# A change to a kernel

A Trainium2 kernel in Tile for eight cores. Each change is traced through the code before it is run; then its result is given, and at the end why.

## The inputs

From the reference program:

~~~python
kernel_name = 'mk_flamingo_gated_d1_seqx_r8_1472a2'
~~~

The reference program's inputs, by name, type and shape, before any split over the cores:

~~~text
x: bfloat16 [4, 256, 256]
ctx_2048: bfloat16 [4, 1601, 256]
g_xattn: bfloat16 [1]
g_ffn: bfloat16 [1]
L0_xattn_Wq: bfloat16 [256, 256]
L0_xattn_bq: bfloat16 [256]
L0_xattn_Wkv: bfloat16 [256, 512]
L0_xattn_bkv: bfloat16 [512]
L0_xattn_Wp: bfloat16 [256, 256]
L0_xattn_bp: bfloat16 [256]
L0_ffn_router_w: bfloat16 [64, 256]
L0_ffn_gate_up_proj: bfloat16 [64, 128, 256]
L0_ffn_down_proj: bfloat16 [64, 256, 64]
L0_ffn_shared_gate_w: bfloat16 [64, 256]
L0_ffn_shared_up_w: bfloat16 [64, 256]
L0_ffn_shared_down_w: bfloat16 [256, 64]
L0_ffn_shared_expert_gate_w: bfloat16 [1, 256]
~~~

## The kernel

This version passes the check below.

~~~python
import math
import concourse.bass as bass
import concourse.tile as tile
from concourse import mybir
f32 = mybir.dt.float32
bf16 = mybir.dt.bfloat16
f16 = mybir.dt.float16
ALU = mybir.AluOpType
ACT = mybir.ActivationFunctionType
AX = mybir.AxisListType
PSUM = bass.MemoryType.PSUM
RG = [list(range(8))]
NCH = 51
QB = 256
NQB = 4
MAGIC = 12582912.0
LN255 = math.log(255.0)
PAD = -30000.0
AXES = ("core_a", "core_b", "hbm")
def input_shard_spec():
    return {
        "L0_ffn_gate_up_proj": (AXES, None, None),
        "L0_ffn_down_proj": (AXES, None, None),
    }
def kernel(tc, ins, outs):
    nc = tc.nc
    ET = mybir.EngineType
    from contextlib import ExitStack
    with ExitStack() as es:
        cp = es.enter_context(tc.tile_pool(name="const", bufs=1))
        wk = es.enter_context(tc.tile_pool(name="work", bufs=2))
        pp = es.enter_context(tc.tile_pool(name="ps", bufs=1, space=PSUM))
        with tc.manual_schedule(engines={ET.PE, ET.Activation, ET.DVE, ET.Pool}):
            body(tc, nc, ins, outs, cp, wk, pp)
def body(tc, nc, ins, outs, cp, wk, pp):
    out = outs[0][:, :, :].flatten_outer_dims()
    x = ins["x"][:, :, :].flatten_outer_dims()
    ctx = ins["ctx_2048"][:, :, :].flatten_outer_dims()
    def ps2(shape=(128, 1024), dt=f32):
        return pp.tile(list(shape), dt, tag="mx", name="mx", bufs=2)
    def ps1(shape=(128, 512), dt=f32):
        return pp.tile(list(shape), dt, tag="st", name="st", bufs=3)
    def psa(shape=(128, 512), dt=f32):
        return pp.tile(list(shape), dt, tag="acc", name="acc", bufs=1)
    pid = nc.sync.partition_id()
    wqkv = cp.tile([128, 2, 768], bf16, name="wqkv")
    nc.scalar.dma_start(out=wqkv[:, :, 256:768], in_=ins["L0_xattn_Wkv"][:, :].rearrange("(k p) n -> p k n", p=128))
    bkv = cp.tile([128, 512], bf16, name="bkv")
    nc.vector.memset(bkv[:], 0.0)
    nc.scalar.dma_start(out=bkv[0:1, :], in_=ins["L0_xattn_bkv"][:].unsqueeze(0))
    nc.scalar.dma_start(out=wqkv[:, :, 0:256], in_=ins["L0_xattn_Wq"][:, :].rearrange("(k p) n -> p k n", p=128))
    bqb = cp.tile([128, 256], bf16, name="bqb")
    nc.scalar.dma_start(out=bqb[:], in_=ins["L0_xattn_bq"][:].unsqueeze(0).to_broadcast([128, 256]))
    xt = cp.tile([128, 256], bf16, name="xt")
    nc.sync.dma_start(out=xt[:], in_=x[bass.ds(pid * 128, 128), :])
    cxl = wk.tile([128, 7, 256], bf16, tag="c35", name="cxl", bufs=2)
    cmain = ctx[0:6144, :].rearrange("(i r) f -> r i f", i=6)
    nc.sync.dma_start(out=cxl[:, 6, :], in_=ctx[bass.ds(pid * 19 + 6143, 128), :])
    nc.sync.dma_start(out=cxl[:, 0:2, :], in_=cmain[bass.ds(pid * 128, 128), 0:2, :])
    nc.sync.dma_start(out=cxl[:, 2:6, :], in_=cmain[bass.ds(pid * 128, 128), 2:6, :])
    gts = cp.tile([128, 2, 1], bf16, name="gts")
    nc.sync.dma_start(out=gts[:, 0, :], in_=ins["g_xattn"][:].unsqueeze(0).to_broadcast([128, 1]))
    nc.sync.dma_start(out=gts[:, 1, :], in_=ins["g_ffn"][:].unsqueeze(0).to_broadcast([128, 1]))
    gun = cp.tile([128, 8, 256], bf16, name="gun")
    nc.sync.dma_start(out=gun[:], in_=ins["L0_ffn_gate_up_proj"][:, :, :].rearrange("e n f -> n e f"))
    dn = cp.tile([128, 2, 8, 64], bf16, name="dn")
    for k in range(2):
        nc.sync.dma_start(out=dn[:, k], in_=ins["L0_ffn_down_proj"][:, k * 128:(k + 1) * 128, :].rearrange("e p i -> p e i"))
    wp = cp.tile([32, 8, 256], bf16, name="wp")
    nc.sync.dma_start(out=wp[:], in_=ins["L0_xattn_Wp"][:, :].rearrange("(r p) f -> p r f", p=32))
    bp = cp.tile([1, 256], bf16, name="bp")
    nc.sync.dma_start(out=bp[:], in_=ins["L0_xattn_bp"][:].unsqueeze(0))
    rwn = cp.tile([65, 256], bf16, name="rwn")
    nc.sync.dma_start(out=rwn[0:64, :], in_=ins["L0_ffn_router_w"][:, :])
    nc.sync.dma_start(out=rwn[64:65, :], in_=ins["L0_ffn_shared_expert_gate_w"][:, :])
    sgun = cp.tile([128, 256], bf16, name="sgun")
    nc.sync.dma_start(out=sgun[0:64, :], in_=ins["L0_ffn_shared_gate_w"][:, :])
    nc.sync.dma_start(out=sgun[64:128, :], in_=ins["L0_ffn_shared_up_w"][:, :])
    sdn = cp.tile([128, 2, 64], bf16, name="sdn")
    nc.sync.dma_start(out=sdn[:], in_=ins["L0_ffn_shared_down_w"][:, :].rearrange("(k p) i -> p k i", p=128))
    xm = cp.tile([128, NQB, 256], bf16, name="xm")
    xmv = x.rearrange("(q s) f -> s q f", q=NQB)
    for j in range(4):
        nc.sync.dma_start(out=xm[32 * j:32 * j + 32], in_=xmv[bass.ds(pid * 32, 32), :, :])
    identf = cp.tile([128, 128], f32, name="identf")
    nc.gpsimd.memset(identf[:], 1.0)
    nc.gpsimd.affine_select(out=identf[:], in_=identf[:], compare_op=ALU.is_equal, fill=0.0, base=0, pattern=[[-1, 128]], channel_multiplier=1)
    identb = cp.tile([128, 128], bf16, name="identb")
    nc.gpsimd.tensor_copy(identb[:], identf[:])
    identh = cp.tile([128, 128], f16, name="identh")
    nc.gpsimd.tensor_copy(identh[:], identf[:])
    onesb = cp.tile([128, 128], bf16, name="onesb")
    nc.gpsimd.memset(onesb[:], 1.0)
    chalf = cp.tile([128, 1], f32, name="chalf")
    nc.gpsimd.memset(chalf[:], -0.5)
    cmagic = cp.tile([128, 1], f32, name="cmagic")
    nc.gpsimd.memset(cmagic[:], MAGIC)
    cnmagic = cp.tile([128, 1], f32, name="cnmagic")
    nc.gpsimd.memset(cnmagic[:], -MAGIC)
    onesh = cp.tile([128, 32], f16, name="onesh")
    nc.gpsimd.memset(onesh[:], 1.0)
    c1024 = cp.tile([128, 128], f16, name="c1024")
    nc.gpsimd.memset(c1024[:], 1024.0)
    qaug = cp.tile([128, 8, 2, 4, 32], f16, name="qaug")
    kaug = cp.tile([128, 2, NCH, 32], f16, name="kaug")
    padm = cp.tile([128, 2], f32, name="padm")
    def late_constants():
        nc.gpsimd.memset(qaug[:], 0.0)
        nc.gpsimd.memset(qaug[:, :, :, :, 18:19], 1.0)
        nc.gpsimd.memset(kaug[:], 0.0)
        nc.gpsimd.memset(kaug[:, :, :, 16:18], 1.0)
        nc.gpsimd.memset(padm[:], 0.0)
        nc.gpsimd.affine_select(out=padm[:, 0:1], in_=padm[:, 0:1], compare_op=ALU.is_ge, fill=PAD, base=-1, pattern=[[0, 1]], channel_multiplier=1)
        nc.gpsimd.affine_select(out=padm[:, 1:2], in_=padm[:, 1:2], compare_op=ALU.is_ge, fill=PAD, base=-14, pattern=[[0, 1]], channel_multiplier=1)
        nc.gpsimd.affine_select(out=padm[:, 1:2], in_=padm[:, 1:2], compare_op=ALU.is_ge, fill=PAD, base=18, pattern=[[0, 1]], channel_multiplier=-1)
        for h in range(2):
            nc.gpsimd.tensor_copy(kaug[:, h, 48, 18:19], padm[:, 0:1])
            nc.gpsimd.tensor_copy(kaug[:, h, 50, 18:19], padm[:, 1:2])
    sel = cp.tile([64, 2, 18], f32, name="sel")
    sel4 = cp.tile([128, 32], bf16, name="sel4")
    def selectors():
        nc.gpsimd.memset(sel[:], 0.0)
        nc.gpsimd.memset(sel[0:1, :, 16:17], 1.0)
        for h in range(2):
            nc.gpsimd.tensor_copy(sel[32:64, h, 0:16], identf[32:64, 32 + 16 * h:32 + 16 * h + 16])
        for j in range(4):
            rows = slice(32 * j, 32 * j + 32)
            nc.gpsimd.tensor_copy(sel4[rows, :], identf[rows, 32 * j:32 * j + 32])
    ksend = wk.tile([128, 8, 8, 32], f16, tag="c4", name="ksend", bufs=4)
    vsend = cp.tile([128, 8, 7, 32], f32, name="vsend")
    xT = cp.tile([128, 2, 128], bf16, name="xT")
    cxT = wk.tile([128, 7, 2, 128], bf16, tag="c35", name="cxT", bufs=2)
    s6 = cp.tile([128, 6], f32, name="s6")
    mv = cp.tile([128, 2], f32, name="mv")
    ve = cp.tile([128, 1], f32, name="ve")
    rs4 = cp.tile([128, 1], f32, name="rs4")
    bq4 = cp.tile([128, 256], f32, name="bq4")
    def ctx_tr(c0, c1, eng):
        pt = ps1((128, 4, 2, 128), bf16)
        for c in range(c0, c1):
            for k in range(2):
                nc.tensor.transpose(pt[:, c - c0, k, :], cxl[:, c, k * 128:(k + 1) * 128], identb[:])
        f = nc.scalar.copy if eng == 0 else nc.vector.tensor_copy
        f(cxT[:, c0:c1], pt[:, 0:c1 - c0])
    def kv_proj(dst, c):
        nc.tensor.matmul(dst, lhsT=onesb[:], rhs=bkv[:], start=True, stop=False)
        for k in range(2):
            nc.tensor.matmul(dst, lhsT=cxT[:, c, k, :], rhs=wqkv[:, k, 256:768], start=False, stop=(k == 1))
    def quant(dst, src, g0, n):
        sh = [128, n, 16]
        sc = wk.tile(sh, f32, name=f"qs{n}")
        rc = wk.tile(sh, f32, name=f"qr{n}")
        t1 = wk.tile(sh + [16], f32, name=f"qt{n}")
        s4 = src.rearrange("p n (g d) -> p n g d", d=16)
        nc.vector.tensor_reduce(out=sc[:], in_=s4, axis=AX.X, op=ALU.max, apply_absolute_value=True)
        nc.vector.tensor_scalar(out=sc[:], in0=sc[:], scalar1=1.0 / 127.0, scalar2=1e-8, op0=ALU.mult, op1=ALU.max)
        nc.vector.reciprocal(rc[:], sc[:])
        nc.vector.tensor_tensor(out=t1[:], in0=s4, in1=rc[:].unsqueeze(3).to_broadcast(sh + [16]), op=ALU.mult)
        fl = t1[:].rearrange("p n g d -> p (n g d)")
        nc.scalar.activation(fl, fl, ACT.Identity, bias=cmagic[:])
        yield
        nc.vector.tensor_scalar(out=fl, in0=fl, scalar1=MAGIC - 127.0, scalar2=MAGIC + 127.0, op0=ALU.max, op1=ALU.min)
        for i in range(n):
            nc.vector.scalar_tensor_tensor(
                out=ksend[:, :, g0 + i, :].rearrange("p s (h d) -> p s h d", h=2),
                in0=t1[:, i].rearrange("p (s h) d -> p s h d", h=2), scalar=-MAGIC,
                in1=sc[:, i].rearrange("p (s h) -> p s h", h=2).unsqueeze(3).to_broadcast([128, 8, 2, 16]),
                op0=ALU.add, op1=ALU.mult)
        yield
    nc.vector.bn_stats(s6[:], xt[:])
    nc.vector.bn_aggr(mv[:], s6[:])
    nc.vector.tensor_scalar(out=ve[:], in0=mv[:, 1:2], scalar1=1e-5, scalar2=None, op0=ALU.add)
    nc.gpsimd.tensor_tensor(out=rs4[:], in0=ve[:], in1=chalf[:], op=ALU.pow)
    nc.gpsimd.tensor_scalar(out=rs4[:], in0=rs4[:], scalar1=-0.25, scalar2=0.0, op0=ALU.mult, op1=ALU.add)
    nc.gpsimd.tensor_scalar(out=bq4[:], in0=bqb[:], scalar1=0.25, scalar2=0.0, op0=ALU.mult, op1=ALU.add)
    late_constants()
    def kvpair(cs):
        t = ps2((128, 2, 512))
        for n, c in enumerate(cs):
            kv_proj(t[:, n, :], c)
        return t
    def vout(t, n, c):
        nc.scalar.copy(vsend[:, :, c, :], t[:, n, 256:512].rearrange("p (s m) -> p s m", s=8))
    pt = ps1((128, 4, 2, 128), bf16)
    for k in range(2):
        nc.tensor.transpose(pt[:, 1, k, :], xt[:, k * 128:(k + 1) * 128], identb[:])
    for k in range(2):
        nc.tensor.transpose(pt[:, 0, k, :], cxl[:, 6, k * 128:(k + 1) * 128], identb[:])
    nc.scalar.copy(xT[:], pt[:, 1])
    nc.scalar.copy(cxT[:, 6], pt[:, 0])
    ctx_tr(0, 2, 0)
    ctx_tr(2, 6, 1)
    pcs = psa()
    for k in range(2):
        nc.tensor.matmul(pcs[:, 0:256], lhsT=onesb[:], rhs=wqkv[:, k, 0:256], start=(k == 0), stop=(k == 1))
    csb = cp.tile([128, 256], f32, name="csb")
    nc.scalar.copy(csb[:], pcs[:, 0:256])
    tD = ps2((128, 2, 512))
    for k in range(2):
        nc.tensor.matmul(tD[:, 1, 0:256], lhsT=xT[:, k, :], rhs=wqkv[:, k, 0:256], start=(k == 0), stop=(k == 1))
    kv_proj(tD[:, 0, :], 6)
    kq = cp.tile([128, 2, 256], f32, name="kq")
    nc.vector.scalar_tensor_tensor(out=kq[:, 1, :], in0=csb[:], scalar=mv[:, 0:1], in1=tD[:, 1, 0:256], op0=ALU.mult, op1=ALU.subtract)
    nc.vector.scalar_tensor_tensor(out=kq[:, 1, :], in0=kq[:, 1, :], scalar=rs4[:], in1=bq4[:], op0=ALU.mult, op1=ALU.add)
    nc.scalar.copy(kq[:, 0, :], tD[:, 0, 0:256])
    vout(tD, 0, 6)
    qD = quant(None, kq[:], 6, 2)
    tA = kvpair((0, 1))
    next(qD)
    qA = quant(None, tA[:, :, 0:256], 0, 2)
    next(qA)
    next(qD)
    vout(tA, 0, 0)
    vout(tA, 1, 1)
    tB = kvpair((2, 3))
    qB = quant(None, tB[:, :, 0:256], 2, 2)
    next(qB)
    next(qA)
    vout(tB, 0, 2)
    vout(tB, 1, 3)
    tC = kvpair((4, 5))
    qC = quant(None, tC[:, :, 0:256], 4, 2)
    next(qC)
    next(qB)
    next(qC)
    vout(tC, 0, 4)
    vout(tC, 1, 5)
    recvk = wk.tile([128, 8, 256], f16, tag="c4", name="recvk", bufs=4)
    recvv = cp.tile([128, 8, 224], f32, name="recvv")
    with tc.collective(replica_groups=RG, shared_outs=[recvk[:]], sems=1) as cc:
        inc = cc.remote_dma_broadcast_einops(recvk[:], ksend[:].rearrange("p s c n -> p (s c n)"), remote_sem=cc.sems[0], rearrange="R p (S t) -> S p R t")
        cc.wait_inc(cc.sems[0], inc, acquire=[recvk[:]])
    with tc.collective(replica_groups=RG, shared_outs=[recvv[:]], sems=1) as cc:
        inc = cc.remote_dma_broadcast_einops(recvv[:], vsend[:].rearrange("p s c n -> p (s c n)"), remote_sem=cc.sems[0], rearrange="R p (S t) -> S p R t")
        cc.wait_inc(cc.sems[0], inc, acquire=[recvv[:]])
    selectors()
    rk = recvk[:].rearrange("p r (c h d) -> p r c h d", c=8, h=2)
    KT = [cp.tile([128, 1920], f16, name=f"KT{h}") for h in range(2)]
    QT1 = [cp.tile([128, 1024], f16, name=f"QT1_{h}") for h in range(2)]
    QT2 = [cp.tile([128, 1024], f16, name=f"QT2_{h}") for h in range(2)]
    def k_copy(h, eng, i0, i1):
        for i in range(i0, i1):
            eng(kaug[:, h, 8 * i:8 * i + 8, 0:16], rk[:, :, i, h, :])
    def k_rest(h, eng):
        for c, r in ((48, 0), (49, 7), (50, 6)):
            eng(kaug[:, h, c, 0:16], rk[:, r, 6, h, :])
    def k_tr(h, b, eng):
        pt = ps1((128, 4, 128), f16)
        for i in range(4):
            c = (b * 4 + i) * 4
            nc.tensor.transpose(pt[:, i, :], kaug[:, h, c:c + 4, :].rearrange("p c n -> p (c n)"), identh[:])
        eng(KT[h][:, b * 512:(b + 1) * 512], pt[:].rearrange("p i n -> p (i n)"))
    def k_tr_rest(h, eng):
        pt = ps1((32, 3, 128), f16)
        for i in range(3):
            nc.tensor.transpose(pt[:, i, :], kaug[:, h, 48 + i, :], identh[:])
        eng(KT[h][0:32, 1536:1920], pt[:].rearrange("p i n -> p (i n)"))
    def q_copy(h, eng):
        for rep in range(4):
            eng(qaug[:, :, h, rep, 0:16], rk[:, :, 7, h, :])
    def qtr(dst, t, h):
        nc.tensor.transpose(dst, qaug[:, t, h, :, :].rearrange("p r c -> p (r c)"), identh[:])
    def q_tr(h, t0, n, eng):
        pt = ps1((128, 512), f16)
        for t in range(n):
            qtr(pt[:, t * 128:(t + 1) * 128], t0 + t, h)
        eng(QT1[h][:, t0 * 128:(t0 + n) * 128], pt[:, 0:n * 128])
    V, S, G = nc.vector.tensor_copy, nc.scalar.copy, nc.gpsimd.tensor_copy
    q_copy(0, V)
    k_copy(0, V, 0, 6)
    k_rest(0, S)
    q_tr(0, 0, 2, S)
    k_tr(0, 0, V)
    k_tr(0, 1, S)
    k_tr(0, 2, S)
    k_tr_rest(0, S)
    q_copy(1, S)
    k_copy(1, G, 0, 6)
    k_rest(1, G)
    pmax = cp.tile([128, 2, 8, 8], f32, name="pmax")
    nm = cp.tile([128, 2, 8], f32, name="nm")
    vi = cp.tile([128, NCH, 32], f16, name="vi")
    svb = cp.tile([128, 32], f32, name="svb")
    corr = cp.tile([128, 32], f32, name="corr")
    units = [(t, 2, h) for t in (0, 2, 4) for h in range(2)] + [(t, 1, h) for t in (6, 7) for h in range(2)]
    def p1_steps(t0, nt, h):
        lt = lambda j, t: QT1[h][32 * j:32 * j + 32, t * 128:(t + 1) * 128]
        kt = lambda j, a, b: KT[h][32 * j:32 * j + 32, a:b]
        ts = slice(t0, t0 + nt)
        def full(t, g):
            def f():
                two = ps2()
                j0, blk = 2 * (g % 2), g // 2
                for q in range(2):
                    nc.tensor.matmul(two[:, q * 512:(q + 1) * 512], lhsT=lt(j0 + q, t), rhs=kt(j0 + q, blk * 512, (blk + 1) * 512), start=True, stop=True)
                nc.vector.tensor_reduce(out=pmax[:, h, t, g:g + 1], in_=two[:], axis=AX.X, op=ALU.max)
            return f
        def rest():
            two = ps2((128, 2, 512))
            for i in range(nt):
                nc.tensor.matmul(two[:, i, 0:275], lhsT=lt(0, t0 + i), rhs=kt(0, 1536, 1811), start=True, stop=True)
            nc.vector.tensor_reduce(out=pmax[:, h, ts, 6], in_=two[:, 0:nt, 0:275], axis=AX.X, op=ALU.max)
            nc.vector.tensor_reduce(out=nm[:, h, ts], in_=pmax[:, h, ts, 0:7], axis=AX.X, op=ALU.max, negate=True)
            nb4 = nm[:, h, ts].unsqueeze(2).to_broadcast([128, nt, 4])
            nc.vector.tensor_scalar(out=qaug[:, ts, h, :, 16], in0=nb4, scalar1=LN255, scalar2=None, op0=ALU.add)
            nc.vector.scalar_tensor_tensor(out=qaug[:, ts, h, :, 17], in0=nb4, scalar=LN255, in1=qaug[:, ts, h, :, 16], op0=ALU.add, op1=ALU.subtract)
        return [(full(t0 + g // 6, g % 6), 1.131, g % 2) for g in range(6 * nt)] + [(rest, 1.3 if nt == 2 else 0.9, 0)]
    def qt2(t0, nt, h):
        pt = ps1((128, 256), f16)
        for i in range(nt):
            qtr(pt[:, i * 128:(i + 1) * 128], t0 + i, h)
        nc.scalar.copy(QT2[h][:, t0 * 128:(t0 + nt) * 128], pt[:, 0:nt * 128])
    def p2_groups(nt):
        m = 4 // nt
        q = lambda j, b: tuple((j, m * b + i) for i in range(m))
        lo = [(q(0, b), q(1, b)) for b in range(12 // m)]
        hi = [(q(2, b), q(3, b)) for b in range(12 // m)]
        last = (((0, 12), (0, 13)), ((0, 14),)) if nt == 2 else (((0, 12), (0, 13), (0, 14)),)
        return lo, hi, last
    cid = lambda j, i: 4 * i + j if i < 12 else 36 + i
    accS = {}
    orecvs = {}
    ust = {}
    def st_fill(u, k, prs):
        t0, nt, h = units[u]
        w = nt * 128
        d = ust[(u, k)] = {"chunks": [cid(j, i) for pr in prs for (j, i) in pr]}
        n = len(d["chunks"]) * w
        E = d["E"] = wk.tile([128, 1024], f16, name="E", bufs=5)
        off = 0
        for pr in prs:
            dst = ps1()
            for q, (j, i) in enumerate(pr):
                nc.tensor.matmul(dst[:, q * w:(q + 1) * w], lhsT=KT[h][32 * j:32 * j + 32, i * 128:(i + 1) * 128], rhs=QT2[h][32 * j:32 * j + 32, t0 * 128:t0 * 128 + w], start=True, stop=True)
            m = len(pr) * w
            nc.scalar.activation(E[:, off:off + m], dst[:, 0:m], ACT.Exp)
            off += m
        R = d["R"] = wk.tile([128, 1024], f16, name="R", bufs=4)
        nc.gpsimd.tensor_scalar(out=R[:, 0:n], in0=E[:, 0:n], scalar1=1.0, scalar2=1024.0, op0=ALU.mult, op1=ALU.add)
    def accmm(u, k):
        w = units[u][1] * 128
        if u not in accS:
            accS[u] = [psa(), None]
        acc = accS[u][0]
        d = ust[(u, k)]
        n = len(d["chunks"])
        for q, c in enumerate(d["chunks"]):
            for g, lhs, src in ((0, onesh[:], d["E"]), (1, vi[:, c, :], d["R"])):
                nc.tensor.matmul(acc[32 * g:32 * g + 32, 0:w], lhsT=lhs, rhs=src[:, q * w:(q + 1) * w], start=(k == 0 and q == 0), stop=True, skip_group_check=True)
    accT = {}
    pays = [wk.tile([32, 256], bf16, name="pay", bufs=4) for _ in range(NQB)]
    def acc_out(u):
        t0, nt, h = units[u]
        a = wk.tile([64, 256], f32, name=f"accS{h}", bufs=2)
        nc.scalar.copy(a[:, 0:nt * 128], accS[u][0][0:64, 0:nt * 128])
        for i in range(nt):
            accT[(t0 + i, h)] = a[:, i * 128:(i + 1) * 128]
    def finish(t0, nt):
        po = ps1((128, 2 * nt, 18))
        for t in range(nt):
            for h in range(2):
                nc.tensor.matmul(po[:, 2 * t + h, :], lhsT=accT[(t0 + t, h)], rhs=sel[:, h, :], start=True, stop=True)
        r4 = wk.tile([128, 2 * nt, 1], f32, name=f"r4_{nt}")
        nc.vector.reciprocal(r4[:], po[:, :, 16:17])
        nc.vector.tensor_scalar(out=r4[:], in0=r4[:], scalar1=1e-8, scalar2=None, op0=ALU.max)
        pn = wk.tile([128, nt, 32], f32, name=f"pn_{nt}")
        pg = pn[:].rearrange("p t (h d) -> p (t h) d", h=2)
        nc.vector.tensor_tensor(out=pg.rearrange("p (t h) d -> p t h d", h=2), in0=po[:, :, 0:16].rearrange("p (t h) d -> p t h d", h=2), in1=corr[:].rearrange("p (h d) -> p h d", h=2).unsqueeze(1).to_broadcast([128, nt, 2, 16]), op=ALU.subtract)
        nc.vector.tensor_tensor(out=pg, in0=pg, in1=r4[:].to_broadcast([128, 2 * nt, 16]), op=ALU.mult)
        yield 3, 0.7
        pt = ps1()
        for t in range(nt):
            nc.tensor.transpose(pt[0:32, t * 128:(t + 1) * 128], pn[:, t, :], identf[:])
        c0 = t0 % 2 * 128
        nc.scalar.copy(pays[t0 // 2][:, c0:c0 + nt * 128], pt[0:32, 0:nt * 128])
        yield 2, 0
    def exchange(qb):
        orecv = wk.tile([32, 8, 32], bf16, name="orecv", bufs=4)
        with tc.collective(replica_groups=RG, shared_outs=[orecv[:]], sems=1) as cc:
            inc = cc.remote_dma_broadcast_einops(orecv[:], pays[qb][:], remote_sem=cc.sems[0], rearrange="R p (S t) -> S p R t")
            cc.wait_inc(cc.sems[0], inc, acquire=[orecv[:]])
        orecvs[qb] = orecv
    tg = cp.tile([128, 2], f32, name="tg")
    hg = cp.tile([128, 1], f32, name="hg")
    wsend = cp.tile([128, 3072], bf16, name="wsend")
    wall = cp.tile([128, 8, 3072], bf16, name="wall")
    rwT = cp.tile([128, 2, 65], f32, name="rwT")
    sgT = cp.tile([128, 2, 128], bf16, name="sgT")
    sdT = cp.tile([64, 256], bf16, name="sdT")
    vfl = recvv[:].rearrange("p r n -> p (r n)")
    def v_scale():
        vm = cp.tile([128, 32], f32, name="vm")
        nc.vector.tensor_reduce(out=vm[:], in_=vfl.rearrange("p (c n) -> p n c", n=32), axis=AX.X, op=ALU.max, apply_absolute_value=True)
        yield
        yield
        pv = ps1()
        nc.tensor.transpose(pv[0:32, 0:128], vm[:], identf[:])
        vmx = cp.tile([32, 1], f32, name="vmx")
        nc.vector.tensor_reduce(out=vmx[:], in_=pv[0:32, 0:128], axis=AX.X, op=ALU.max)
        vmb = cp.tile([32, 128], f32, name="vmb")
        nc.vector.tensor_scalar(out=vmb[:], in0=identf[0:32, :], scalar1=0.0, scalar2=vmx[:], op0=ALU.mult, op1=ALU.add)
        yield
        pv2 = ps1()
        nc.tensor.matmul(pv2[:, 0:32], lhsT=vmb[:], rhs=identf[0:32, 0:32], start=True, stop=True)
        nc.vector.tensor_scalar(out=svb[:], in0=pv2[:, 0:32], scalar1=1.0 / 127.0, scalar2=1e-8, op0=ALU.mult, op1=ALU.max)
        rvb = cp.tile([128, 32], f32, name="rvb")
        nc.vector.reciprocal(rvb[:], svb[:])
        nc.gpsimd.tensor_tensor(out=vfl.rearrange("p (c n) -> p c n", n=32), in0=vfl.rearrange("p (c n) -> p c n", n=32), in1=rvb[:].unsqueeze(1).to_broadcast([128, 56, 32]), op=ALU.mult)
        yield
        yield
        yield
        yield
        nc.scalar.activation(vfl, vfl, ACT.Identity, bias=cmagic[:])
        vq = wk.tile([128, 8, 7, 32], f16, tag="c35", name="vq", bufs=2)
        vqf = vq[:].rearrange("p r c n -> p (r c n)")
        nc.scalar.activation(vqf, vfl, ACT.Identity, bias=cnmagic[:])
        yield
        yield
        yield
        for i in range(6):
            nc.vector.tensor_scalar(out=vi[:, 8 * i:8 * i + 8, :], in0=vq[:, :, i, :], scalar1=-127.0, scalar2=127.0, op0=ALU.max, op1=ALU.min)
        for c, r in ((48, 0), (49, 7), (50, 6)):
            nc.vector.tensor_scalar(out=vi[:, c, :], in0=vq[:, r, 6, :], scalar1=-127.0, scalar2=127.0, op0=ALU.max, op1=ALU.min)
        yield
        pv = ps1()
        for c in range(NCH):
            nc.tensor.matmul(pv[:, 0:32], lhsT=c1024[:], rhs=vi[:, c, :], start=(c == 0), stop=(c == NCH - 1))
        nc.vector.tensor_tensor(out=corr[:], in0=pv[:, 0:32], in1=svb[:], op=ALU.mult)
        nc.vector.tensor_tensor(out=sel[:, :, 0:16], in0=sel[:, :, 0:16], in1=svb[0:64].rearrange("p (h d) -> p h d", h=2), op=ALU.mult)
    def w_gu(k):
        pt = ps1((128, 8, 128), bf16)
        for e in range(8):
            nc.tensor.transpose(pt[:, e, :], gun[:, e, k * 128:(k + 1) * 128], identb[:])
        for gu in range(2):
            nc.scalar.copy(wsend[:, gu * 1024 + k * 512:gu * 1024 + (k + 1) * 512].rearrange("p (e i) -> p e i", e=8), pt[:, :, gu * 64:(gu + 1) * 64])
    def w_dn():
        pt = ps1((128, 4, 2, 128), bf16)
        for p in range(4):
            for k in range(2):
                nc.tensor.transpose(pt[:, p, k, :], dn[:, k, 2 * p:2 * p + 2, :].rearrange("p e i -> p (e i)"), identb[:])
        nc.scalar.copy(wsend[:, 2048:3072], pt[:].rearrange("p q k n -> p (q k n)"))
    def w_gather():
        with tc.collective(replica_groups=RG, shared_outs=[wall[:]], sems=1) as cc:
            inc = cc.remote_dma_broadcast_einops(wall[:], wsend[:], remote_sem=cc.sems[0], repeat="R p f -> S p R f")
            cc.wait_inc(cc.sems[0], inc, acquire=[wall[:]])
    def w_small():
        pt = ps1((128, 1024), bf16)
        for k in range(2):
            nc.tensor.transpose(pt[:, k * 66:k * 66 + 65], rwn[:, k * 128:(k + 1) * 128], identb[0:65, 0:65])
            nc.tensor.transpose(pt[:, 256 + k * 128:256 + (k + 1) * 128], sgun[:, k * 128:(k + 1) * 128], identb[:])
            nc.tensor.transpose(pt[0:64, 512 + k * 128:512 + (k + 1) * 128], sdn[:, k, :], identb[:])
        nc.scalar.copy(rwT[:], pt[:, 0:132].rearrange("p (k n) -> p k n", k=2)[:, :, 0:65])
        nc.scalar.copy(sgT[:].rearrange("p k n -> p (k n)"), pt[:, 256:512])
        nc.scalar.copy(sdT[:], pt[0:64, 512:768])
        nc.scalar.activation(tg[:].unsqueeze(2), gts[:], ACT.Tanh)
        nc.scalar.mul(hg[:], tg[:, 1:2], 0.5)
    def tail(qb):
        orecv = orecvs[qb]
        end = qb == 3
        tt = lambda shape, dt, name, bufs=2: wk.tile(shape, dt, name=name, bufs=bufs)
        po = ps1()
        nc.tensor.matmul(po[:, 0:256], lhsT=onesb[0:1, :], rhs=bp[:], start=True, stop=False, skip_group_check=True)
        for r in range(8):
            for j in range(4):
                nc.tensor.matmul(po[32 * j:32 * j + 32, 0:256], lhsT=orecv[:, r, :], rhs=wp[:, r, :], start=False, stop=(r == 7), skip_group_check=True)
        x1 = tt([128, 256], f32, "x1", 4)
        nc.vector.scalar_tensor_tensor(out=x1[:], in0=po[:, 0:256], scalar=tg[:, 0:1], in1=xm[:, qb, :], op0=ALU.mult, op1=ALU.add)
        s6 = tt([128, 6], f32, "ts6")
        nc.vector.bn_stats(s6[:], x1[:])
        m2 = tt([128, 2], f32, "tm2")
        nc.vector.bn_aggr(m2[:], s6[:])
        r2 = tt([128, 1], f32, "tr2")
        nc.vector.tensor_scalar(out=r2[:], in0=m2[:, 1:2], scalar1=1e-5, scalar2=None, op0=ALU.add)
        nc.gpsimd.tensor_tensor(out=r2[:], in0=r2[:], in1=chalf[:], op=ALU.pow)
        yield 4, 1.0
        hh = tt([128, 256], f32, "hh")
        nc.vector.tensor_scalar(out=hh[:], in0=x1[:], scalar1=m2[:, 0:1], scalar2=r2[:], op0=ALU.subtract, op1=ALU.mult)
        yield 3, 0.4
        ph = ps1()
        for k in range(2):
            nc.tensor.transpose(ph[:, k * 128:(k + 1) * 128], hh[:, k * 128:(k + 1) * 128], identf[:])
        hT = tt([128, 2, 128], f32, "hT")
        hTb = tt([128, 2, 128], bf16, "hTb")
        S(hTb[:].rearrange("p k n -> p (k n)"), ph[:, 0:256])
        (V if end else S)(hT[:].rearrange("p k n -> p (k n)"), ph[:, 0:256])
        yield 2, 0
        pl = ps1()
        for k in range(2):
            nc.tensor.matmul(pl[:, 0:65], lhsT=hT[:, k, :], rhs=rwT[:, k, :], start=(k == 0), stop=(k == 1))
        for k in range(2):
            nc.tensor.matmul(pl[:, 128:256], lhsT=hTb[:, k, :], rhs=sgT[:, k, :], start=(k == 0), stop=(k == 1))
        lg = tt([128, 256], f32, "lg")
        S(lg[:, 0:65], pl[:, 0:65])
        S(lg[:, 128:256], pl[:, 128:256])
        t8 = tt([128, 8], f32, "t8")
        nc.vector.max(t8[:], lg[:, 0:64])
        lr = tt([128, 64], f32, "lr")
        nc.vector.match_replace(lr[:], t8[:], lg[:, 0:64], -1e30)
        nmx = tt([128, 1], f32, "nmx")
        nc.vector.tensor_scalar(out=nmx[:], in0=t8[:, 0:1], scalar1=-1.0, scalar2=None, op0=ALU.mult)
        yield 2, 0.5
        ea = tt([128, 64], f32, "ea")
        eb = tt([128, 64], f32, "eb")
        sg = tt([128, 1], f32, "sg")
        ths = tt([128, 64], f32, "ths")
        cm = tt([128, 64], f32, "cm")
        cs = tt([128, 1], f32, "cs")
        cw = tt([128, 16], f32, "cw")
        th = wk.tile([128, 4, 256], f32, tag="c4", name="th", bufs=4)
        act = tt([128, 1024], bf16, "act", 2)
        gu_ps = {}
        def gate_up(qt):
            par, e0 = qt // 2, qt % 2 * 256
            t = gu_ps[qt] = ps1((128, 2, 256))
            for gu in range(2):
                for k in range(2):
                    w0 = gu * 1024 + k * 512 + e0
                    for j in range(4):
                        nc.tensor.matmul(t[32 * j:32 * j + 32, gu, :], lhsT=hTb[:, k, 0:32], rhs=wall[:, 2 * j + par, w0:w0 + 256], start=(gu == 0 and k == 0), stop=(k == 1), skip_group_check=True)
            nc.scalar.activation(th[:, qt, :], t[:, 0, :], ACT.Tanh, scale=0.5)
        def gated(qt):
            t = gu_ps[qt]
            nc.vector.scalar_tensor_tensor(out=th[:, qt, :], in0=th[:, qt, :], scalar=1.0, in1=t[:, 0, :], op0=ALU.add, op1=ALU.mult)
            nc.vector.tensor_tensor(out=th[:, qt, :], in0=th[:, qt, :], in1=t[:, 1, :], op=ALU.mult)
        def weigh(qt, eng):
            eng.tensor_tensor(out=act[:, qt * 256:(qt + 1) * 256].rearrange("p (e i) -> p e i", e=4), in0=th[:, qt, :].rearrange("p (e i) -> p e i", e=4), in1=cw[:, qt * 4:qt * 4 + 4].unsqueeze(2).to_broadcast([128, 4, 64]), op=ALU.mult)
        gate_up(0)
        nc.scalar.activation(ea[:], lg[:, 0:64], ACT.Exp, bias=nmx[:])
        nc.scalar.activation(eb[:], lr[:], ACT.Exp, bias=nmx[:])
        if end:
            gate_up(1)
        nc.scalar.activation(sg[:], lg[:, 64:65], ACT.Tanh, scale=0.5)
        nc.scalar.activation(ths[:], lg[:, 128:192], ACT.Tanh, scale=0.5)
        yield 1, 0
        gated(0)
        yield 1, 0.7
        if not end:
            gate_up(1)
        nc.vector.scalar_tensor_tensor(out=cm[:], in0=ea[:], scalar=1.0, in1=eb[:], op0=ALU.mult, op1=ALU.subtract, accum_out=cs[:])
        nc.vector.reciprocal(cs[:], cs[:])
        for j in range(4):
            rows = slice(32 * j, 32 * j + 32)
            (nc.vector if end and j % 2 else nc.gpsimd).tensor_scalar(out=cw[rows, :], in0=cm[rows, 16 * j:16 * j + 16], scalar1=cs[rows, :], scalar2=hg[rows, :], op0=ALU.mult, op1=ALU.mult)
        nc.gpsimd.tensor_scalar(out=sg[:], in0=sg[:], scalar1=0.5, scalar2=0.5, op0=ALU.mult, op1=ALU.add)
        nc.gpsimd.tensor_tensor(out=sg[:], in0=sg[:], in1=hg[:], op=ALU.mult)
        weigh(0, nc.gpsimd)
        yield 1, 0.3
        gated(1)
        yield 1, 0.7
        gate_up(2)
        weigh(1, nc.gpsimd)
        yield 1, 0
        if end:
            gate_up(3)
        gated(2)
        yield 1, 0.7
        if not end:
            gate_up(3)
        weigh(2, nc.vector if end else nc.gpsimd)
        yield 1, 0
        gated(3)
        weigh(3, nc.vector if end else nc.gpsimd)
        nc.vector.scalar_tensor_tensor(out=ths[:], in0=ths[:], scalar=1.0, in1=lg[:, 128:192], op0=ALU.add, op1=ALU.mult)
        acts = tt([128, 64], bf16, "acts")
        nc.vector.scalar_tensor_tensor(out=acts[:], in0=ths[:], scalar=sg[:], in1=lg[:, 192:256], op0=ALU.mult, op1=ALU.mult)
        yield 1, 1.0
        aT = tt([128, 8, 128], bf16, "aT", 2)
        asT = tt([64, 128], bf16, "asT")
        aTf = aT[:].rearrange("p b n -> p (b n)")
        def act_tr(hf, eng):
            pa = ps1((128, 512), bf16)
            for b in range(4):
                nc.tensor.transpose(pa[:, b * 128:(b + 1) * 128], act[:, (hf * 4 + b) * 128:(hf * 4 + b + 1) * 128], identb[:])
            eng(aTf[:, hf * 512:(hf + 1) * 512], pa[:])
        act_tr(0, S)
        yield 3, 0
        act_tr(1, V if end else S)
        pas = ps1((128, 128), bf16)
        nc.tensor.transpose(pas[0:64, :], acts[:], identb[:])
        S(asT[:], pas[0:64, :])
        yield 2, 0
        y = ps1()
        for b in range(8):
            for j in range(4):
                w0 = 2048 + (b % 4) * 256
                nc.tensor.matmul(y[32 * j:32 * j + 32, 0:256], lhsT=aT[:, b, 32 * j:32 * j + 32], rhs=wall[:, 2 * j + b // 4, w0:w0 + 256], start=(b == 0), stop=(b == 7), skip_group_check=True)
        nc.tensor.matmul(y[0:32, 0:256], lhsT=asT[:, 0:32], rhs=sdT[:], start=False, stop=True, skip_group_check=True)
        ysb = tt([128, 256], bf16, "ysb")
        S(ysb[:], y[:, 0:256])
        yield 2, 0
        pf = ps1()
        nc.tensor.matmul(pf[0:32, 0:256], lhsT=sel4[:], rhs=ysb[:], start=True, stop=True)
        yo = tt([32, 256], bf16, "yo", 4)
        nc.vector.tensor_tensor(out=yo[:], in0=pf[0:32, 0:256], in1=x1[0:32, :], op=ALU.add)
        yield 4, 0.4
        every = wk.tile([32, 8, 256], bf16, tag="c4", name="every", bufs=4)
        with tc.collective(replica_groups=RG, shared_outs=[every[:]], sems=1) as cc:
            inc = cc.remote_dma_broadcast_einops(every[:], yo[:], remote_sem=cc.sems[0], repeat="R p f -> S p R f")
            cc.wait_inc(cc.sems[0], inc, acquire=[every[:]])
        nc.sync.dma_start(out=out[qb * QB:(qb + 1) * QB, :].rearrange("(r p) f -> p r f", p=32), in_=every[:])
    jobs = []
    def tick():
        work = 0.0
        for jb in list(jobs):
            jb[1] -= 1
            if jb[1] <= 0:
                r = next(jb[0], -1)
                if r == -1:
                    jobs.remove(jb)
                    continue
                jb[1], c = r or (1, 0)
                work += c
        return work
    def add_job(g):
        jobs.append([g, 1])
    def block(qb):
        yield from finish(*((2 * qb, 2) if qb < 3 else (7, 1)))
        exchange(qb)
        yield 4, 0
        yield from tail(qb)
    def seq(*fs):
        for f in fs:
            f()
            yield
    add_job(v_scale())
    add_job(seq(
        lambda: q_tr(1, 0, 2, S), lambda: k_tr(1, 0, S), lambda: k_tr(1, 1, S), lambda: (k_tr(1, 2, S), k_tr_rest(1, S)),
        lambda: q_tr(0, 2, 3, S), lambda: q_tr(1, 2, 3, S), lambda: q_tr(0, 5, 3, S), lambda: q_tr(1, 5, 3, S),
        lambda: w_gu(0), lambda: w_gu(1), w_dn, w_gather, w_small))
    p1 = [(f, c, hf, u if k == len(st) - 1 else None) for u in range(len(units)) for st in [p1_steps(*units[u])] for k, (f, c, hf) in enumerate(st)]
    ready = {}
    t1 = t2 = ticked = 0.0
    i1 = 0
    have_q = set()
    behind = []
    def drain_acc():
        u, k, _, fin = behind.pop(0)
        accmm(u, k)
        if fin:
            acc_out(u)
            t0, nt, h = units[u]
            if h == 1:
                if t0 == 6:
                    add_job(finish(6, 1))
                else:
                    add_job(block(t0 // 2))
    def run_p1():
        nonlocal i1, t1
        f, c, _, fin = p1[i1]
        f()
        i1 += 1
        t1 += c
        if fin is not None:
            ready[fin] = t1
    u, k = 0, 0
    while u < len(units):
        if u not in have_q:
            t2 = max(t2, ready[u] + (2.4 if i1 < len(p1) else 0.8)) if u in ready else max(t2, t1 + 0.01)
        if i1 < len(p1) and t1 <= t2:
            run_p1()
        elif u not in have_q:
            qt2(*units[u])
            have_q.add(u)
            los, his, last = p2_groups(units[u][1])
            k = 0
            t2 += 0.9
        else:
            if los or his:
                first, second = (los, his) if i1 < len(p1) and p1[i1][2] == 1 else (his, los)
                g, fin = (first or second).pop(0), False
            else:
                g, fin = last, True
            st_fill(u, k, g)
            behind.append((u, k, g, fin))
            t2 += 1.03 if len(g) == 2 else 0.6
            if i1 < len(p1) and t1 <= t2 + 0.3:
                run_p1()
            if len(behind) > 3:
                drain_acc()
            k += 1
            if fin:
                u += 1
        now = min(t1, t2) if i1 < len(p1) else t2
        while ticked + 1.1 <= now:
            ticked += 1.1
            t1 += tick()
    while behind:
        drain_acc()
    while jobs:
        tick()
~~~

## The check

Each version is built for the chip and then run in the instruction-level simulator with its race detector on. The run must end, and the outputs must be finite and agree with the reference within bounds. A version can fail by a data race, a semaphore race, a deadlock, NaN or inf, wrong values, a read of memory that it has not written, or a refusal by the build. The simulator fills memory that was never written with NaN and refuses most reads of bytes that still belong to an earlier tile. Tile gives a tile its slot at its first write; tiles of one tag take their slots in the order in which the code first writes them, while other ready work may be reordered; a deadlock over slots is found when the kernel is built. The race detector takes semaphore waits and drains, with what follows from them, as order. Queue order serves between TensorE's matmuls and transposes, except in the row-tile case below; on another engine it does not order a compute instruction's write after an earlier compute instruction's read, whatever the distance. It also counts as data races, when nothing orders them, two engines on one PSUM bank and 32-partition quadrant, reads included; two matmuls from different row tiles of one tiling mode into one bank and quadrant; and two Pool instructions in which different Q7 cores both read or both write the same 16 partitions, the cores being counted from each operand's start partition. A wait on an engine's compute instruction covers its earlier compute instructions. Most reads of SBUF or PSUM bytes last written under another tensor's name are refused, padding included.

## Change 1, to the kernel above

~~~diff
--- before.py
+++ after.py
@@ -472,10 +472,10 @@
         r2 = tt([128, 1], f32, "tr2")
         nc.vector.tensor_scalar(out=r2[:], in0=m2[:, 1:2], scalar1=1e-5, scalar2=None, op0=ALU.add)
         nc.gpsimd.tensor_tensor(out=r2[:], in0=r2[:], in1=chalf[:], op=ALU.pow)
-        yield 4, 1.0
+        yield 2, 1.0
         hh = tt([128, 256], f32, "hh")
         nc.vector.tensor_scalar(out=hh[:], in0=x1[:], scalar1=m2[:, 0:1], scalar2=r2[:], op0=ALU.subtract, op1=ALU.mult)
-        yield 3, 0.4
+        yield 1, 0.4
         ph = ps1()
         for k in range(2):
             nc.tensor.transpose(ph[:, k * 128:(k + 1) * 128], hh[:, k * 128:(k + 1) * 128], identf[:])
@@ -483,7 +483,7 @@
         hTb = tt([128, 2, 128], bf16, "hTb")
         S(hTb[:].rearrange("p k n -> p (k n)"), ph[:, 0:256])
         (V if end else S)(hT[:].rearrange("p k n -> p (k n)"), ph[:, 0:256])
-        yield 2, 0
+        yield 1, 0
         pl = ps1()
         for k in range(2):
             nc.tensor.matmul(pl[:, 0:65], lhsT=hT[:, k, :], rhs=rwT[:, k, :], start=(k == 0), stop=(k == 1))
@@ -573,12 +573,12 @@
                 nc.tensor.transpose(pa[:, b * 128:(b + 1) * 128], act[:, (hf * 4 + b) * 128:(hf * 4 + b + 1) * 128], identb[:])
             eng(aTf[:, hf * 512:(hf + 1) * 512], pa[:])
         act_tr(0, S)
-        yield 3, 0
+        yield 1, 0
         act_tr(1, V if end else S)
         pas = ps1((128, 128), bf16)
         nc.tensor.transpose(pas[0:64, :], acts[:], identb[:])
         S(asT[:], pas[0:64, :])
-        yield 2, 0
+        yield 1, 0
         y = ps1()
         for b in range(8):
             for j in range(4):
@@ -587,7 +587,7 @@
         nc.tensor.matmul(y[0:32, 0:256], lhsT=asT[:, 0:32], rhs=sdT[:], start=False, stop=True, skip_group_check=True)
         ysb = tt([128, 256], bf16, "ysb")
         S(ysb[:], y[:, 0:256])
-        yield 2, 0
+        yield 1, 0
         pf = ps1()
         nc.tensor.matmul(pf[0:32, 0:256], lhsT=sel4[:], rhs=ysb[:], start=True, stop=True)
         yo = tt([32, 256], bf16, "yo", 4)
@@ -611,12 +611,17 @@
                 jb[1], c = r or (1, 0)
                 work += c
         return work
-    def add_job(g):
-        jobs.append([g, 1])
+    end_phase = [False]
+    def add_job(g, first=False):
+        jobs.insert(0 if first else len(jobs), [g, 1])
     def block(qb):
         yield from finish(*((2 * qb, 2) if qb < 3 else (7, 1)))
         exchange(qb)
-        yield 4, 0
+        yield 3, 0
+        while not end_phase[0]:
+            yield
+        if qb < 3:
+            yield 1 + 4 * qb, 0
         yield from tail(qb)
     def seq(*fs):
         for f in fs:
@@ -643,7 +648,7 @@
                 if t0 == 6:
                     add_job(finish(6, 1))
                 else:
-                    add_job(block(t0 // 2))
+                    add_job(block(t0 // 2), t0 == 7)
     def run_p1():
         nonlocal i1, t1
         f, c, _, fin = p1[i1]
@@ -680,6 +685,7 @@
             k += 1
             if fin:
                 u += 1
+        end_phase[0] = i1 == len(p1)
         now = min(t1, t2) if i1 < len(p1) else t2
         while ticked + 1.1 <= now:
             ticked += 1.1
~~~

### Trace

1. Hunks, in order.
 - `tail`: `yield 4, 1.0`→2, `yield 3, 0.4`→1 and the `yield 2, 0` after hTb/hT→1. This moves the first writes of tags hh, hTb, hT and lg in program order.
 - `tail` end: the yields around `act_tr`, `pas`, `y` and `ysb` become 1. These touch tags act, aT, asT, ysb and PSUM tag st.
 - `add_job` can insert at the front, and `end_phase` is a Python flag.
 - `block`: the tail is held until `end_phase[0]`, then delayed `1 + 4 * qb` ticks for qb<3.
 - `drain_acc`: block 3 goes first in `jobs`.
 - Main loop: sets `end_phase[0] = i1 == len(p1)` before ticking.
 No semaphore, shape or index changes; only trace order does. PE, Activation, DVE and Pool are under `manual_schedule`, so trace order is queue order on each.

2. When does `end_phase` become true, and are blocks 0 to 2 already waiting? p1 costs 6·(12·1.131+1.3)+4·(6·1.131+0.9) = 119.98. Each block's `yield 3, 0.7` in `finish` adds 0.7 to t1. A two-tile unit costs t2 0.9+13·1.03 = 14.29; a one-tile unit costs 0.9+6·1.03+0.6 = 7.68.
 - Unit 0: ready 14.87, starts 17.27, ends 31.56. Unit 1 starts 32.14, unit 2 47.02, unit 3 62.59, unit 4 77.46.
 - Unit 5: ready 89.23+1.4 = 90.63, starts 93.03, ends 107.32. Unit 6 runs to 115.0, unit 7 to 122.7.

3. Block 2 is added when unit 5's last group drains, three fills into unit 6: t2 = 107.32+0.9+3.09 = 111.31. Ticks fall at multiples of 1.1, so finish starts at 111.1. It continues at 114.4 (+3), reaches `exchange` at 116.6 (+2) and tests the flag at 119.9 (+3). The last p1 step starts with t1 = 119.98+2.1−0.9 = 121.18. It needs t1 ≤ t2+0.3, so t2 ≥ 120.88; unit 7 reaches this at 121.05. The flag is therefore set at the 121.0 tick or the next, after block 2's test. All three blocks are waiting, and all pass the `while` on the same tick; call it tick 0.

4. Tail starts: `yield 1 + 4 * qb, 0` gives ticks 1, 5 and 9. Delays from a tail's start: hh +2, ph/hTb/hT +3, pl/lg +4, gate_up(0) +6 (`yield 2, 0.5` is unchanged), gated(0) +7, gate_up(1) +8, gated(1) +9, gate_up(2) +10, gated(2) +11, gate_up(3) +12, gated(3)/acts +13, act_tr(0) +14, act_tr(1) +15, y +16, pf +17, every +21.

5. Does PSUM tag st (bufs=3) hold? Only `gu_ps` tiles live across yields. qb0 holds ticks 7–8, 9–10, 11–12, 13–14. qb1 holds 11–12 to 17–18, qb2 15–16 to 21–22. At most two are held, leaving one slot for `st_fill` and the transposes. By counts alone this fits.

6. Does block 3 collide, since its tail holds gate_up(0) and gate_up(1) together? t2 ends near 138.06, so about 16 ticks pass in the main loop. Block 3 starts finish at tick 16 and its tail at 16+3+2+3 = 24, with gate_up(0) at 30. qb2's gated(3) is at 22, so no overlap occurs there.

7. SBUF tags with bufs=2 and three tails in flight: does qb2's tile come after qb0's last read in trace order?
 - tr2, tm2, hh, hT: lives of a few ticks; these fit.
 - act: first written at +8, last read at +15. qb0 ends at 16, qb2 begins at 17; fits.
 - ths, sg: written +6, last read +13. qb0 ends at 14, qb2 begins at 15; fits.
 - hTb: written +3, last read by `lhsT=hTb[:, k, 0:32]` in gate_up(3) at +12. qb0 ends at 13; qb2 writes at 12. Three tiles are live against two slots.
 - lg: written +4 by `S(lg[:, 0:65], pl[:, 0:65])`, last read at +13 by `in1=lg[:, 192:256]` in the acts instruction. qb0 ends at 14; qb2 writes at 13. Again three against two (qb0, qb1 and qb2 write at 5, 9, 13).
 - x1 has bufs 4, so it fits.

8. Can another engine's progress resolve the lg overlap? At tick 13 qb2's Activation copy into lg must wait until qb0's lg slot is released. The release needs qb0's `nc.vector.scalar_tensor_tensor(out=acts[:], ... in1=lg[:, 192:256] ...)`, traced at tick 14 on DVE. Ahead of it on DVE, at tick 13, stands qb2's `nc.vector.max(t8[:], lg[:, 0:64])`, which reads the lg that cannot yet be written. VectorE's queue is strict FIFO by the Trainium skill's page "TensorE: Matmul & The Clock Gate", and DVE is in the manual schedule. So copy waits for acts, acts waits behind max, and max waits for copy: a closed cycle. qb1's lg gives no relief, since its last read is at tick 18.

9. hTb closes a cycle of its own one tick earlier. `S(hTb[:]...)` of qb2 at tick 12 waits for qb0's gate_up(3) matmuls at tick 13. The ph tile keeps one st slot until that S has run. Tick 12 falls near 134.2, inside unit 9's full groups, so an `st_fill` with two `ps1` tiles follows before tick 13. Their Exp activations are queued behind the blocked S. All three st slots are then taken and PE cannot reach gate_up(3).

10. Could qb2 be a tick later, which would remove both overlaps (qb0 precedes qb2 in `jobs`)? That needs the flag set at least a tick before block 2's test at 119.9. Step 3 shows t2 must reach 120.88, so the relative offset stays 8 ticks against the 9 that hTb and lg each need.

11. c4 holds four `th` or `every` tiles. qb2's `th` is first written at tick 15, when ksend and recvk are long free and only qb0 and qb1 hold one. The moved tails read rwT, sgT, sdT and wall, all written by the `seq` job much earlier. Neither gives an earlier fault.

12. Weighing: nothing unwritten is read and no operand changes. The slot cycle on hTb, then on lg, follows from fixed trace order and is independent of run timing, so it comes first. The forecast is that the build finds a deadlock over slots. The remaining doubt is the hand-computed tick alignment, which is one tick wide.

Verdict before the run: it deadlocks (chance of passing: 8 in 100).

### Result

The version deadlocked.

~~~text
concourse.bass_interp.DeadlockException: Deadlock detected!
Tile hTb_3573 (needed by I-3574, InstTensorCopy from kernel.py::484) is waiting for a slot of tag 'hTb' (without tag= or offset=, a tile's tag is its name) of pool 'work' (bufs=2); all of that tag's slots are held by hTb_3084, hTb_3333.
Tile st_3608 (needed by I-3609, InstMatmult from kernel.py::519) is waiting for a slot of tag 'st' (without tag= or offset=, a tile's tag is its name) of pool 'ps' (bufs=3); all of that tag's slots are held by st_3569, st_3577, st_3583.
If the tiles on a line above must be live at the same time, raise bufs= for their tag or give some of them another tag.
Core 0, ins I-3575, InstTensorCopy from kernel.py::485 deadlocked waiting for instruction I-3574, InstTensorCopy from kernel.py::484 to start in instruction I-3575
Core 0, ins I-3582, InstActivation from kernel.py::336 deadlocked waiting for instruction I-3575, InstTensorCopy from kernel.py::485 to start in instruction I-3582
Core 0, ins I-3588, InstActivation from kernel.py::336 deadlocked waiting for instruction I-3582, InstActivation from kernel.py::336 to start in instruction I-3588
Core 0, ins I-3590, InstTensorScalarPtr from kernel.py::339 deadlocked waiting for instruction I-3582, InstActivation from kernel.py::336 to complete in instruction I-3590
Core 0, ins I-3590, InstTensorScalarPtr from kernel.py::339 deadlocked waiting for instruction I-3588, InstActivation from kernel.py::336 to complete in instruction I-3590
Core 0, ins I-3610, InstMatmult from kernel.py::519 deadlocked waiting for instruction I-3609, InstMatmult from kernel.py::519 to start in instruction I-3610
Core 0, ins I-3611, InstMatmult from kernel.py::519 deadlocked waiting for instruction I-3609, InstMatmult from kernel.py::519 to start in instruction I-3611
Core 0, ins I-3612, InstMatmult from kernel.py::519 deadlocked waiting for instruc
~~~

## Trying a fix

Step 9 found this: hTb_3573 waits on hTb_3084 and hTb_3333, while st_3569, st_3577 and st_3583 bar st_3608, the tile for gate_up(3). The offset of 8 in `yield 1 + 4 * qb, 0` must reach 9; widening it also cures lg without more SBUF.

~~~diff
--- before.py
+++ after.py
@@ -622,5 +622,5 @@
             yield
         if qb < 3:
-            yield 1 + 4 * qb, 0
+            yield 1 + 5 * qb, 0
         yield from tail(qb)
     def seq(*fs):
~~~

Tails start at ticks 1, 6 and 11. Block 2 writes hTb at 14 and lg at 15, after block 0's last reads at 13 and 14. The gate tiles never hold more than two st slots, and block 3 still starts near tick 24, after block 1 has released its tiles. SBUF stays as it was. The doubt is a race that the deadlock hid in the new Pool order; a pass is likelier. Chance of passing: 84 in 100.

The patched version passed the check.

The run confirms that starts at ticks 1, 6 and 11 break the slot cycle; the patched version was not run on a chip. It cures the fault and gives up a little overlap: tails 1 and 2 start one and two ticks later. "after block 1 has released its tiles" is false for `yo`, which the exchange reads at tick 27, and for `every`, which is first written at that tick; both tags have four slots. `bufs=3` for `hTb` and `lg` is another place, unproven.

## Why change 1 failed

Under `manual_schedule` trace order is queue order on the engines it lists, so a tile that reuses a slot is safe where its first write comes, in trace order, after the last access (here a read) of the tile that held it. Where the write comes first, the build deadlocks if that read cannot run until the write has: here `gate_up(3)` needed an `st` slot, and all three were held by tiles whose readers stood on Activation at or behind the blocked `hTb` copy. The check's text states the slot rule; the code fixes the order. Before the change each tail started as its units finished, well over 20 ticks apart, so three never overlapped on the tags with two slots.

On a chip. The build stops while the instructions are being ordered, so no program exists and nothing reaches a chip.

The trace in hindsight. The forecast was right, and by the right cause.

Step 11 is false in "only qb0 and qb1 hold one": at tick 15 block 0's `th` has had its last read, `weigh(3)`, at tick 14 (1+13), so by trace order only block 1's remains. Nothing hung on it.

The recounts in steps 2, 3 and 10 hold. The result settles the tick-alignment doubt of step 12. The `lg` cycle of step 8 was not reported and was not run on its own; the patched version spaces `lg` as well as `hTb`.

To carry over. When a change moves the start times of generator jobs that share tags under a manual schedule, tabulate for each tag the tick of first write and last read per job, and look for a write that needs a reused slot before the last read of the tile it replaces. There, follow the queues and the PSUM slots that the stalled engine keeps full: it deadlocks if that read waits, directly or through them, for the write.
